# Re-ordering the last two tiles of the second FFN across Pool, DVE, ACT and PE, with the last tile's quantise and transpose split in two

A Trainium2 kernel in raw Bass, reviewed for correctness before it was run.

## The reference

~~~python
import numpy as np
import jax
import jax.numpy as jnp
def _softmax(x, axis=-1):
    return jax.nn.softmax(x, axis=axis)
def _gelu(x):
    return jax.nn.gelu(x, approximate=True)
def _silu(x):
    return jax.nn.silu(x)
def _sigmoid(x):
    return jax.nn.sigmoid(x)
def _layernorm(x, axis=-1, eps=1e-05):
    m = jnp.mean(x, axis=axis, keepdims=True)
    v = jnp.var(x, axis=axis, keepdims=True)
    return (x - m) / jnp.sqrt(v + eps)
def _scatter_add(tgt, idx, src, axis=0):
    return tgt.at[idx].add(src)
def _segment_sum(src, seg, n):
    return jax.ops.segment_sum(src, seg, n)
kernel_name = 'mk_macaron_d1_jaxref_r4_01ad4f'
def setup_inputs(seed: int=0):
    np.random.seed(seed)
    _w = jnp.asarray
    def _L0_attn_setup():
        import math
        import jax, jax.numpy as jnp
        import numpy as np
        B, S, D = (4, 512, 256)
        def _complex_proj(x, W, b):
            p = jnp.einsum('bsd,ed->bse', x, W) + b
            p = p.reshape(*x.shape[:-1], x.shape[-1], 2)
            return (p[..., 0], p[..., 1])
        key = jax.random.key(seed)
        ks = jax.random.split(key, 9)
        sd = 1.0 / math.sqrt(D)
        return {'hidden_states': jax.random.normal(ks[0], (B, S, D), jnp.float32), 'Wq': jax.random.normal(ks[1], (2 * D, D), jnp.float32) * sd, 'bq': jax.random.normal(ks[2], (2 * D,), jnp.float32) * 0.01, 'Wk': jax.random.normal(ks[3], (2 * D, D), jnp.float32) * sd, 'bk': jax.random.normal(ks[4], (2 * D,), jnp.float32) * 0.01, 'Wv': jax.random.normal(ks[5], (2 * D, D), jnp.float32) * sd, 'bv': jax.random.normal(ks[6], (2 * D,), jnp.float32) * 0.01, 'Wo': jax.random.normal(ks[7], (D, 2 * D), jnp.float32) * sd, 'bo': jax.random.normal(ks[8], (D,), jnp.float32) * 0.01}
    _L0_attn_in = _L0_attn_setup()
    def _L0_ffn_setup():
        import jax, jax.numpy as jnp
        import numpy as np
        BLOCK = 16
        _GRID = jnp.array([0.0, 0.5, 1.0, 1.5, 2.0, 3.0, 4.0, 6.0], dtype=jnp.float32)
        _MID = jnp.array([0.25, 0.75, 1.25, 1.75, 2.5, 3.5, 5.0], dtype=jnp.float32)
        def fp4_quant_dequant(x):
            shape = x.shape
            xb = x.reshape(shape[:-1] + (shape[-1] // BLOCK, BLOCK))
            scale = jnp.max(jnp.abs(xb), axis=-1, keepdims=True) / 6.0
            scale = jnp.maximum(scale, jnp.float32(1e-12))
            xn = xb / scale
            idx = jnp.searchsorted(_MID, jnp.abs(xn))
            q = _GRID[idx] * jnp.sign(xn) * scale
            return q.reshape(shape)
        def fp4_linear(x, w):
            xq = fp4_quant_dequant(x)
            wq = fp4_quant_dequant(w)
            return jnp.einsum('bsk,nk->bsn', xq, wq)
        key = jax.random.key(seed)
        k1, k2, k3, k4 = jax.random.split(key, 4)
        H, I = (256, 704)
        x = jax.random.normal(k1, (4, 1024, H), dtype=jnp.float32)
        w_gate = jax.random.normal(k2, (I, H), dtype=jnp.float32) * 0.02
        w_up = jax.random.normal(k3, (I, H), dtype=jnp.float32) * 0.02
        w_down = jax.random.normal(k4, (H, I), dtype=jnp.float32) * 0.02
        return {'x': x, 'w_gate': w_gate, 'w_up': w_up, 'w_down': w_down}
    _L0_ffn_in = _L0_ffn_setup()
    _d = {'L0_attn_hidden_states': _L0_attn_in['hidden_states'], 'L0_attn_Wq': _L0_attn_in['Wq'], 'L0_attn_bq': _L0_attn_in['bq'], 'L0_attn_Wk': _L0_attn_in['Wk'], 'L0_attn_bk': _L0_attn_in['bk'], 'L0_attn_Wv': _L0_attn_in['Wv'], 'L0_attn_bv': _L0_attn_in['bv'], 'L0_attn_Wo': _L0_attn_in['Wo'], 'L0_attn_bo': _L0_attn_in['bo'], 'L0_ffn_w_gate': _L0_ffn_in['w_gate'], 'L0_ffn_w_up': _L0_ffn_in['w_up'], 'L0_ffn_w_down': _L0_ffn_in['w_down']}
    _x0 = _d['L0_attn_hidden_states']
    _d['L0_attn_hidden_states'] = jax.random.normal(jax.random.fold_in(jax.random.key(seed), 1), (2, 2048, 256), dtype=_x0.dtype)
    del _x0
    return _d
def reference(L0_attn_hidden_states, L0_attn_Wq, L0_attn_bq, L0_attn_Wk, L0_attn_bk, L0_attn_Wv, L0_attn_bv, L0_attn_Wo, L0_attn_bo, L0_ffn_w_gate, L0_ffn_w_up, L0_ffn_w_down):
    def _L0_attn_ref(hidden_states, Wq, bq, Wk, bk, Wv, bv, Wo, bo):
        import math
        import jax, jax.numpy as jnp
        import numpy as np
        B, S, D = (4, 512, 256)
        def _complex_proj(x, W, b):
            p = jnp.einsum('bsd,ed->bse', x, W) + b
            p = p.reshape(*x.shape[:-1], x.shape[-1], 2)
            return (p[..., 0], p[..., 1])
        dim = hidden_states.shape[-1]
        qr, qi = _complex_proj(hidden_states, Wq, bq)
        kr, ki = _complex_proj(hidden_states, Wk, bk)
        vr, vi = _complex_proj(hidden_states, Wv, bv)
        scale = 1.0 / math.sqrt(dim)
        scores = (jnp.einsum('bsd,btd->bst', qr, kr) + jnp.einsum('bsd,btd->bst', qi, ki)) * scale
        w = jax.nn.softmax(scores, axis=-1)
        o_r = jnp.einsum('bst,btd->bsd', w, vr)
        o_i = jnp.einsum('bst,btd->bsd', w, vi)
        out = jnp.stack([o_r, o_i], axis=-1).reshape(*hidden_states.shape[:-1], 2 * dim)
        return jnp.einsum('bse,de->bsd', out, Wo) + bo
    def _L0_ffn_ref(x, w_gate, w_up, w_down):
        import jax, jax.numpy as jnp
        import numpy as np
        BLOCK = 16
        _GRID = jnp.array([0.0, 0.5, 1.0, 1.5, 2.0, 3.0, 4.0, 6.0], dtype=jnp.float32)
        _MID = jnp.array([0.25, 0.75, 1.25, 1.75, 2.5, 3.5, 5.0], dtype=jnp.float32)
        def fp4_quant_dequant(x):
            shape = x.shape
            xb = x.reshape(shape[:-1] + (shape[-1] // BLOCK, BLOCK))
            scale = jnp.max(jnp.abs(xb), axis=-1, keepdims=True) / 6.0
            scale = jnp.maximum(scale, jnp.float32(1e-12))
            xn = xb / scale
            idx = jnp.searchsorted(_MID, jnp.abs(xn))
            q = _GRID[idx] * jnp.sign(xn) * scale
            return q.reshape(shape)
        def fp4_linear(x, w):
            xq = fp4_quant_dequant(x)
            wq = fp4_quant_dequant(w)
            return jnp.einsum('bsk,nk->bsn', xq, wq)
        gate = fp4_linear(x, w_gate)
        y = fp4_linear(x, w_up)
        h = jax.nn.silu(gate) * y
        return fp4_linear(h, w_down)
    x = L0_attn_hidden_states
    x = x + 0.5 * _L0_ffn_ref(_layernorm(x, axis=-1), L0_ffn_w_gate, L0_ffn_w_up, L0_ffn_w_down)
    x = x + _L0_attn_ref(_layernorm(x, axis=-1), L0_attn_Wq, L0_attn_bq, L0_attn_Wk, L0_attn_bk, L0_attn_Wv, L0_attn_bv, L0_attn_Wo, L0_attn_bo)
    x = x + 0.5 * _L0_ffn_ref(_layernorm(x, axis=-1), L0_ffn_w_gate, L0_ffn_w_up, L0_ffn_w_down)
    return x
_drawn_inputs = setup_inputs
def setup_inputs(seed=0):
    import zlib
    import numpy as np
    out = dict(_drawn_inputs(seed))
    spreads = {}
    factors = {'L0_attn_bq': 35.959, 'L0_attn_bk': 64.0, 'L0_attn_bv': 3.854, 'L0_attn_bo': 5.913}
    for name, (base, spread) in spreads.items():
        noise = np.random.default_rng([zlib.crc32(name.encode()), seed]).standard_normal(out[name].shape)
        drawn = base * np.exp(spread * noise) if base else spread * noise
        out[name] = jnp.asarray(drawn.astype(out[name].dtype))
    for name, factor in factors.items():
        out[name] = (out[name] * factor).astype(out[name].dtype)
    return out
~~~

## The kernel before

This version passed the check below.

Parts that the change does not touch are left out, as marked.

~~~python
from contextlib import ExitStack
import numpy as np
import concourse.bass as bass
from concourse import mybir
F32 = mybir.dt.float32
F32R = mybir.dt.float32r
ALU = mybir.AluOpType
ACT = mybir.ActivationFunctionType
AX_X = mybir.AxisListType.X
P = 128
BLOCK = 16
SIX = 6.0
TINY = 1e-12
EPS = 1e-5
ROUND = float(2 ** 22)
INV_SIX_UP = float(np.float32(1.0 / 6.0) * np.float32(1.0 + 2.0 ** -22))
def between(c, first, last):
    return first <= c <= last if isinstance(c, int) else True
def macaron_kernel(nc, x_in, wq, bq, wk, bk, wv, bv, wo, bo, w_gate, w_up, w_down, out):
    T, D = x_in.shape
    I = w_gate.shape[0]
    E = wq.shape[0]
    B = 2
    S = T // B
    NT = T // P
    NS = S // P
    KD = D // P
    KE = E // P
    G = 2 * I
    GT = G // P
    Z = I + D
    ZB = Z // BLOCK
    HB = I // BLOCK
    HK = I // P
    HR = I - HK * P
    NG = S // 512
    QT = 4
    NQ = NT // QT
    HQ = NQ // B
    CH = NS
    VH = NS // 2
    RING = CH + 6
    PR = 4
    VW = 2 * D + 2
    ROOT = float(np.sqrt(D))
    SCALE = 1.0 / float(np.sqrt(D))
    LEAD = 4
    NCH = NT + LEAD
    NW = 6
    assert HR == 64 and G == GT * P and GT * D == 4 * I and E == 4 * P and NS == 16
    ctx = ExitStack()
    with ctx:
        def sb(name, shape, dt=F32, at=ctx):
            return at.enter_context(nc.sbuf_tensor(name, shape, dt))
        def ps(name, shape):
            return ctx.enter_context(nc.psum_tensor(name, shape, F32))
        def sem(name):
            return ctx.enter_context(nc.semaphore(name))
# ... lines 59 to 170 left out
        x_tot, x_nm, x_var, x_eps = sem("x_tot"), sem("x_nm"), sem("x_var"), sem("x_eps")
        stat_set, mv_done, g_stats, g_rstd, g_nmr = (sem("stat_set"), sem("mv_done"), sem("g_stats"),
                                                     sem("g_rstd"), sem("g_nmr"))
        total_done, nmean_done, stats_done = sem("total_done"), sem("nmean_done"), sem("stats_done")
        var_eps, rstd_done, nmr_done = sem("var_eps"), sem("rstd_done"), sem("nmr_done")
        gu_done, silu_done, gu_read, xn_done = sem("gu_done"), sem("silu_done"), sem("gu_read"), sem("xn_done")
        gate_done = sem("gate_done")
        amax_done, up_done, inv_done = sem("amax_done"), sem("up_done"), sem("inv_done")
        y_done, yx_done, abs_done = sem("y_done"), sem("yx_done"), sem("abs_done")
        rnd_done, grid_done, zq_done = sem("rnd_done"), sem("grid_done"), sem("zq_done")
        T_done, hi_done, sub_done, lo_done = sem("T_done"), sem("hi_done"), sem("sub_done"), sem("lo_done")
        first_lo, late_hi, late_lo = sem("first_lo"), sem("late_hi"), sem("late_lo")
        dn_done, down_done, x_new, x_last = sem("dn_done"), sem("down_done"), sem("x_new"), sem("x_last")
        o_eps, o_rstd, o_nmr = sem("o_eps"), sem("o_rstd"), sem("o_nmr")
        xk_done, xk2_done, kT_done, khi_done, klo_done = (sem("xk_done"), sem("xk2_done"), sem("kT_done"),
                                                          sem("khi_done"), sem("klo_done"))
        r_done, r_std, rb_done = sem("r_done"), sem("r_std"), sem("rb_done")
        v_done, vhi_done, vlo_done, ones_set = sem("v_done"), sem("vhi_done"), sem("vlo_done"), sem("ones_set")
        q_done, qhi_done, qlo_done, xb_done = sem("q_done"), sem("qhi_done"), sem("qlo_done"), sem("xb_done")
        s_done, evac_done, top_done, topT_done, m_done = (sem("s_done"), sem("evac_done"), sem("top_done"),
                                                          sem("topT_done"), sem("m_done"))
        mr_done = sem("mr_done")
        sh_done, spread_done, diff_done, exp_done = (sem("sh_done"), sem("spread_done"), sem("diff_done"),
                                                    sem("exp_done"))
        phi_done, plo_done, pv_done, ri_done, x_att = (sem("phi_done"), sem("plo_done"), sem("pv_done"),
# ... lines 196 to 198 left out
        block = ctx.enter_context(nc.Block())
        def blocks(ap):
            return ap.rearrange("p (b k) -> p b k", k=BLOCK)
        def spread(ap, n):
            return ap.unsqueeze(2).to_broadcast([P, n, BLOCK])
        def ffn_rounds(step, first):
# ... lines 205 to 208 left out
        def ahead(k):
            return between(k, -LEAD, NT - LEAD - 1)
        def chain(k):
            return between(k, -LEAD, NT - 1)
        def number(f, k):
            return NCH * f + k + LEAD + 1
        def number_lo(f, k):
            return (NCH - 2) * f + k + LEAD + 1
        def last(k):
            return isinstance(k, int) and k == NT - 1
        def late(k):
            return k >= NT - 2
        def T_bank(k):
            return bank5[:, 0:2, :] if k == NT - 2 else bank2[:]
        def early(k):
# ... lines 224 to 309 left out
        def _(pool):
# ... lines 311 to 316 left out
            def inverse_std(n):
                t = slice(QT * n, QT * (n + 1))
                pool.wait_ge(stats_done, NT + QT * (n + 1))
                nc.gpsimd.tensor_tensor(out=var[:, t], in0=var[:, t], in1=eps_all[:, t],
                                        op=ALU.add).then_inc(var_eps, 1)
                pool.wait_ge(var_eps, n + 1)
                nc.gpsimd.tensor_tensor(out=rstd[:, t], in0=var[:, t], in1=mhalf[:, t],
                                        op=ALU.pow).then_inc(rstd_done, 1)
                pool.wait_ge(rstd_done, n + 1)
                nc.gpsimd.tensor_tensor(out=nmr[:, t], in0=nmean[:, t], in1=rstd[:, t],
                                        op=ALU.mult).then_inc(nmr_done, 1)
            pool.wait_ge(half_set, 2)
            def group_std(g):
                q = slice(4 * g, 4 * g + 4)
                if g < 2:
                    pool.wait_ge(x_var, 4 * (g + 1))
                    nc.gpsimd.tensor_tensor(out=var[:, q], in0=var[:, q], in1=eps_all[:, q],
                                            op=ALU.add).then_inc(x_eps, 1)
                    pool.wait_ge(x_eps, g + 1)
                else:
                    pool.wait_ge(g_stats, 2 * (g - 1))
                nc.gpsimd.tensor_tensor(out=rstd[:, q], in0=var[:, q], in1=mhalf[:, q],
                                        op=ALU.pow).then_inc(g_rstd, 1)
                pool.wait_ge(g_rstd, g + 1)
                nc.gpsimd.tensor_tensor(out=nmr[:, q], in0=nmean[:, q], in1=rstd[:, q],
                                        op=ALU.mult).then_inc(g_nmr, 1)
            def output_std(g):
                q = slice(4 * g, 4 * g + 4)
                pool.wait_ge(stats_done, 4 * (g + 1))
                nc.gpsimd.tensor_tensor(out=var[:, q], in0=var[:, q], in1=eps_all[:, q],
                                        op=ALU.add).then_inc(o_eps, 1)
                pool.wait_ge(o_eps, g + 1)
                nc.gpsimd.tensor_tensor(out=rstd[:, q], in0=var[:, q], in1=mhalf[:, q],
                                        op=ALU.pow).then_inc(o_rstd, 1)
                pool.wait_ge(o_rstd, g + 1)
                nc.gpsimd.tensor_tensor(out=nmr[:, q], in0=nmean[:, q], in1=rstd[:, q],
                                        op=ALU.mult).then_inc(o_nmr, 1)
            def weight_q(i):
                c = slice(i * I, (i + 1) * I)
                pool.wait_ge(wc["neg"], i // 2 + 1)
                pool.wait_ge(wc["grid"], i + 1)
                last = nc.gpsimd.tensor_tensor(out=blocks(wraw[:, c]), in0=blocks(wgrid[:, i % 2, :]),
                                               in1=spread(wsm[:, 2, i * HB:(i + 1) * HB], HB), op=ALU.mult)
# ... lines 360 to 366 left out
            def broadcast_biases():
                pool.wait_ge(b_in, 16 * 4)
                nc.gpsimd.tensor_copy(bkB[:], b3[:, 1, :].unsqueeze(2).to_broadcast([P, KE, P]))
                nc.gpsimd.tensor_copy(bvB[:],
                                      b3[:, 2, :].unsqueeze(2).to_broadcast([P, KE, P])).then_inc(aw["bcast"], 1)
            def output_bias():
                pool.wait_ge(aw["rows_s"], 2)
                nc.gpsimd.tensor_tensor(out=bias_row[:], in0=bias_row[:], in1=bo_row[:],
                                        op=ALU.add).then_inc(aw["bias"], 1)
            def ffn_step(f):
                def residual(t, par):
                    pool.wait_ge(down_done, (NT - 1) * f + t + 1)
                    nc.gpsimd.tensor_tensor(out=x[:, t, :], in0=x[:, t, :], in1=down[:, par, :],
                                            op=ALU.add).then_inc(x_new, 1)
                def scaled_x(k):
                    pool.wait_ge(inv_done, number(f, k))
                    pool.wait_ge(rnd_done, number(f, k) - 1)
                    nc.gpsimd.tensor_tensor(out=blocks(y[:, I:Z]), in0=blocks(z[:, I:Z]),
                                            in1=spread(s_inv[:, HB:ZB], D // BLOCK),
                                            op=ALU.mult).then_inc(yx_done, 1)
                def quantised(k, par):
                    pool.wait_ge(grid_done, number(f, k))
                    if f or between(k, 1 - LEAD, NT - 1):
                        pool.wait_ge(T_done, number(f, k) - 1)
                    pieces = []
                    if ahead(k):
                        pieces += [(I, Z, Z + HR - D)]
                    if hidden(k):
                        pieces += [(0, I, 0), (I - HR, I, I)]
                    for lo, hi, to in pieces:
                        nb = (hi - lo) // BLOCK
                        last = nc.gpsimd.tensor_tensor(out=blocks(zq[:, to:to + hi - lo]), in0=blocks(grid[:, lo:hi]),
                                                       in1=spread(s_neg[:, par, lo // BLOCK:hi // BLOCK], nb),
                                                       op=ALU.mult)
                    last.then_inc(zq_done, 1)
                def step(c, par):
                    if hidden(c - 1) and c < NT:
                        residual(c - 1, 1 - par)
                    if hidden(c + 2) and ahead(c + 2):
                        scaled_x(c + 2)
                    if chain(c + 1) and not late(c + 1):
                        quantised(c + 1, 1 - par)
                    if f == 0 and c >= 0 and c % 4 == 0 and c // 4 + 2 < NT // 4:
                        group_std(c // 4 + 2)
                    if f == 0 and c % 4 == 1 and 5 <= c < NT:
                        output_std((c - 5) // 4)
                    if f == 0 and c == NT:
                        output_bias()
                return step
# ... lines 416 to 427 left out
            ffn_rounds(first_ffn, -2)
            pool.wait_ge(aw["bias"], 1)
            def p_lower(n, c):
                pool.wait_ge(phi_done, CH * n + c + 1)
                nc.gpsimd.tensor_tensor(out=lower_buf(n, c), in0=score_buf(n, c), in1=upper_buf(n, c).bitcast(F32),
                                        op=ALU.subtract).then_inc(plo_done, 1)
            def add_bias(t):
                pool.wait_ge(rb_done, t // NS + 1)
                if t < NS:
                    pool.wait_ge(xk_done, NS)
                else:
                    pool.wait_ge(xk2_done, NS)
                nc.gpsimd.tensor_tensor(out=x[:, t, :], in0=x[:, t, :], in1=bias_row[:],
                                        op=ALU.add).then_inc(xb_done, 1)
            def keys_normalised(g):
                pool.wait_ge(o_nmr, NG + g + 1)
                if g:
                    pool.wait_ge(kT_done, NG + g)
                else:
                    pool.wait_ge(pv_done, CH * (HQ - 2) + 12)
                for a in range(4):
                    t = NS + 4 * g + a
                    nc.gpsimd.tensor_scalar(out=xn[:, a, :], in0=x[:, t, :], scalar1=nmean[:, t:t + 1],
                                            scalar2=rstd[:, t:t + 1], op0=ALU.add,
                                            op1=ALU.mult).then_inc(xk2_done, 1)
            for n in range(1, NQ):
                for c in range(CH):
# ... lines 455 to 492 left out
        def _(dve):
# ... lines 494 to 523 left out
            def weight_y(i):
# ... lines 525 to 527 left out
                nc.vector.tensor_tensor(out=blocks(wy[:, i % 2, :]), in0=blocks(wraw[:, i * I:(i + 1) * I]),
                                        in1=spread(wsm[:, 3, i * HB:(i + 1) * HB], HB),
                                        op=ALU.mult).then_inc(wc["y"], 1)
            def weight_grid(i):
                wabs_i = wabs[i % 2 if i < 4 else 0]
                dve.wait_ge(wc["y"], i + 1)
                dve.wait_ge(wc["abs"], i + 1)
                if i:
                    dve.wait_ge(wc["grid"], i)
                nc.vector.scalar_tensor_tensor(out=wrnd[:], in0=wabs_i, scalar=ROUND, in1=wy[:, i % 2, :],
                                               op0=ALU.max, op1=ALU.add).then_inc(wc["rnd"], 1)
# ... lines 539 to 541 left out
                nc.vector.scalar_tensor_tensor(out=wgrid[:, i % 2, :], in0=wabs_i, scalar=ROUND, in1=wrnd[:],
                                               op0=ALU.max, op1=ALU.subtract).then_inc(wc["grid"], 1)
            def row_term(t):
                if t:
# ... lines 546 to 549 left out
            def row_terms_whole(b):
                t = slice(b * NS, (b + 1) * NS)
                dve.wait_ge(r_done, (b + 1) * NS)
                nc.vector.tensor_tensor(out=r_all[:, t], in0=r_all[:, t], in1=rstd[:, t],
                                        op=ALU.mult).then_inc(r_std, 1)
                dve.wait_ge(r_std, b + 1)
                nc.vector.tensor_scalar(out=r_all[:, t], in0=r_all[:, t], scalar1=r0[:], scalar2=None,
                                        op0=ALU.add).then_inc(rb_done, 1)
            def ffn_step(f):
                def product(t):
                    dve.wait_ge(silu_done, NT * f + t + 1)
                    dve.wait_ge(gu_done, NT * f + t + 1)
                    nc.vector.tensor_tensor(out=z[:, 0:I], in0=gu[:, I:G], in1=silu[:],
                                            op=ALU.mult).then_inc(gu_read, 1)
                def scales(k, par):
                    lo, hi = part(k)
                    n = slice(lo // BLOCK, hi // BLOCK)
                    if hi == Z:
                        dve.wait_ge(xn_done, NT * f + k + LEAD + 1)
                    if lo == 0:
                        dve.wait_ge(gu_read, NT * f + k + 1)
                    nc.vector.tensor_reduce(out=amax[:, n], in_=blocks(z[:, lo:hi]), axis=AX_X, op=ALU.max,
                                            apply_absolute_value=True).then_inc(amax_done, 1)
                    dve.wait_ge(amax_done, number(f, k))
                    nc.vector.scalar_tensor_tensor(out=s_up[:, n], in0=amax[:, n], scalar=TINY * SIX,
                                                   in1=c_up[:, n], op0=ALU.max, op1=ALU.mult).then_inc(up_done, 1)
                    if f or between(k, 2 - LEAD, NT - 1):
                        dve.wait_ge(zq_done, number(f, k) - 2)
                    nc.vector.scalar_tensor_tensor(out=s_neg[:, par, n], in0=amax[:, n], scalar=TINY * SIX,
                                                   in1=c_neg[:, n], op0=ALU.max, op1=ALU.mult)
                    dve.wait_ge(up_done, number(f, k))
                    if between(k, 1, NT - 1) and ahead(k - 1):
                        dve.wait_ge(yx_done, NT * f + k + LEAD)
                    nc.vector.reciprocal(s_inv[:, n], s_up[:, n]).then_inc(inv_done, 1)
                def to_grid(k):
                    lo, hi = part(k)
                    y_k = z if last(k) else y
# ... lines 587 to 589 left out
                    if hi == Z:
                        dve.wait_ge(yx_done, NT * f + k + LEAD + 1)
                    dve.wait_ge(abs_done, number(f, k))
                    nc.vector.scalar_tensor_tensor(out=rounded[:, lo:hi], in0=abs_k, scalar=ROUND,
                                                   in1=y_k[:, lo:hi], op0=ALU.max,
                                                   op1=ALU.add).then_inc(rnd_done, 1)
                    dve.wait_ge(rnd_done, number(f, k))
                    if f or between(k, 1 - LEAD, NT - 1):
                        dve.wait_ge(zq_done, number(f, k) - 1)
                    nc.vector.scalar_tensor_tensor(out=grid[:, lo:hi], in0=abs_k, scalar=ROUND,
                                                   in1=rounded[:, lo:hi], op0=ALU.max,
                                                   op1=ALU.subtract).then_inc(grid_done, 1)
                def scaled(k):
                    lo, hi = part(k)
                    dve.wait_ge(inv_done, number(f, k))
                    if lo == I:
                        nc.vector.tensor_tensor(out=blocks(y[:, I:Z]), in0=blocks(z[:, I:Z]),
                                                in1=spread(s_inv[:, HB:ZB], D // BLOCK),
                                                op=ALU.mult).then_inc(yx_done, 1)
                    else:
                        nc.vector.tensor_tensor(out=blocks((z if last(k) else y)[:, 0:I]), in0=blocks(z[:, 0:I]),
                                                in1=spread(s_inv[:, 0:HB], HB),
                                                op=ALU.mult).then_inc(y_done, 1)
                        dve.wait_ge(y_done, NT * f + k + 1)
                def blocks_of(c, par):
                    if c == NT - 3:
                        scales(NT - 1, par)
                        scaled(NT - 1)
                        to_grid(NT - 2)
                        quantised_late(NT - 2, 1 - par)
                        return
                    if c < -3 and chain(c + 1):
                        to_grid(c + 1)
                    if chain(c + 2):
                        scales(c + 2, par)
                    if c >= -3 and chain(c + 1):
                        to_grid(c + 1)
                    if f and hidden(c) and not late(c):
# ... lines 628 to 633 left out
                        tile_statistics(4 * g)
                        tile_statistics(4 * g + 1)
                    if c % 4 == 3 and g < NT // 4:
                        tile_statistics(4 * g + 2)
                        tile_statistics(4 * g + 3)
                        group_statistics(g)
                def lower_first(k, par):
                    dve.wait_ge(hi_done, number(f, k))
                    nc.vector.tensor_tensor(out=T_lo[:, par, 0:4, :],
                                            in0=bank2[:, 0, :].rearrange("p (n t) -> p n t", t=P),
                                            in1=T_hi[:, par, 0:4, :].bitcast(F32),
                                            op=ALU.subtract).then_inc(first_lo, 1)
                def lower_late(k, par):
                    bank = T_bank(k).rearrange("p a (n t) -> p (a n) t", t=P)
                    dve.wait_ge(late_hi, 2 * f + k - NT + 3)
                    nc.vector.tensor_tensor(out=T_lo[:, par, 0:4, :], in0=bank[:, 0:4, :],
                                            in1=T_hi[:, par, 0:4, :].bitcast(F32),
                                            op=ALU.subtract).then_inc(late_lo, 1)
                    dve.wait_ge(hi_done, number(f, k))
                    nc.vector.tensor_tensor(out=T_lo[:, par, 4:HK, :], in0=bank[:, 4:HK, :],
                                            in1=T_hi[:, par, 4:HK, :].bitcast(F32), op=ALU.subtract)
                    nc.vector.tensor_tensor(out=T_hi[HR:P, par, HK + KD, :], in0=bank[HR:P, HK + KD, :],
                                            in1=T_hi[HR:P, par, HK + KD, :].bitcast(F32),
                                            op=ALU.subtract).then_inc(late_lo, 1)
                def quantised_late(k, par):
                    dve.wait_ge(grid_done, number(f, k))
                    dve.wait_ge(T_done, number(f, k - 1))
                    nc.vector.tensor_tensor(out=blocks(zq[:, 0:I]), in0=blocks(grid[:, 0:I]),
                                            in1=spread(s_neg[:, par, 0:HB], HB), op=ALU.mult)
                    nc.vector.tensor_tensor(out=blocks(zq[:, I:I + HR]), in0=blocks(grid[:, I - HR:I]),
                                            in1=spread(s_neg[:, par, HB - HR // BLOCK:HB], HR // BLOCK),
                                            op=ALU.mult).then_inc(zq_done, 1)
                def residual_last():
                    dve.wait_ge(dn_done, NT * (f + 1))
                    nc.vector.scalar_tensor_tensor(out=x[:, NT - 1, :], in0=dn_last, scalar=0.5, in1=x[:, NT - 1, :],
                                                   op0=ALU.mult, op1=ALU.add).then_inc(x_last, 1)
                def step(c, par):
                    blocks_of(c, par)
                    if f == 0:
                        input_statistics(c)
                    if hidden(c + 3):
                        product(c + 3)
                    if c == NT - 2:
                        quantised_late(NT - 1, 1 - par)
                        lower_late(c, par)
                    if c == NT - 1:
                        lower_late(c, par)
                        if f:
                            residual_last()
                return step, blocks_of, product, residual_last, scales, to_grid, scaled
            first_ffn, first_blocks, first_product, first_residual_last, *_ = ffn_step(0)
            second_ffn, second_blocks, second_product, _, scales, to_grid, scaled = ffn_step(1)
            dve.wait_ge(gate_in, 16 * 3)
            weight_scales(1, 0, 2)
            weight_y(0)
            weight_y(1)
            weight_grid(0)
            dve.wait_ge(up_in, 16)
            weight_scales(2, 2, 4)
# ... lines 693 to 754 left out
            def new_x(n, a):
                t = QT * n + a
                dve.wait_ge(ri_done, t + 1)
                nc.vector.scalar_tensor_tensor(out=x[:, t, :], in0=out_banks[a][:, 0:D], scalar=rinv[:, a:a + 1],
                                               in1=x[:, t, :], op0=ALU.mult, op1=ALU.add).then_inc(x_att, 1)
            def finish(n):
                dve.wait_ge(pv_done, CH * (n + 1))
# ... lines 762 to 893 left out
        def _(act):
# ... lines 895 to 986 left out
            def ffn_step(f):
                def absolute(k):
                    lo, hi = part(k)
                    if last(k):
# ... lines 991 to 997 left out
                    if f or between(k, 1 - LEAD, NT - 1):
                        act.wait_ge(grid_done, number(f, k) - 1)
                    if f and at(k, 1):
                        act.wait_ge(x_att, NT)
                    nc.scalar.activation(yabs_of(f, k, lo, hi), y[:, lo:hi], ACT.Abs, scale=ROUND).then_inc(abs_done, 1)
                def down_out(t, par):
                    act.wait_ge(dn_done, NT * f + t + 1)
                    if f or between(t, 2, NT - 1):
                        act.wait_ge(x_new, (NT - 1) * f + t - 1)
                    nc.scalar.activation(down[:, par, :], dn, ACT.Copy, scale=0.5).then_inc(down_done, 1)
                def bank_of(k):
                    return T_bank(k).rearrange("p a (n t) -> p (a n) t", t=P)
                def chain_upper(k, par):
                    bank = bank_of(k)
                    t = slice(0, HK + 1 + KD) if hidden(k) else slice(HK, HK + KD)
                    act.wait_ge(T_done, number(f, k))
                    nc.scalar.activation(T_hi[:, par, t, :], bank[:, t, :], ACT.Copy).then_inc(hi_done, 1)
                def late_upper(k, par):
                    bank = bank_of(k)
                    act.wait_ge(T_done, number(f, k))
                    nc.scalar.activation(T_hi[:, par, 0:4, :], bank[:, 0:4, :], ACT.Copy).then_inc(late_hi, 1)
                    nc.scalar.activation(T_hi[:, par, 4:8:3, :], bank[:, 4:8:3, :], ACT.Copy).then_inc(hi_done, 1)
                def chain_rest(k, par):
                    bank = bank_of(k)
                    t = slice(4 if f and k != NT - 3 else 0, HK + KD) if hidden(k) else slice(HK, HK + KD)
                    act.wait_ge(sub_done, number_lo(f, k))
                    last = nc.scalar.activation(T_lo[:, par, t, :], bank[:, t, :], ACT.Copy)
                    if hidden(k):
                        last = nc.scalar.activation(T_hi[HR:P, par, HK + KD, :], bank[HR:P, HK + KD, :], ACT.Copy)
                    last.then_inc(lo_done, 1)
                def silu_gate(t):
                    act.wait_ge(gate_done, NT * f + t + 1)
                    if f or between(t, 1, NT - 1):
                        act.wait_ge(gu_read, NT * f + t)
                    nc.scalar.activation(silu[:], gu[:, 0:I], ACT.Silu).then_inc(silu_done, 1)
                def normalise(t):
                    if f:
                        act.wait_ge(nmr_done, t // QT + 1)
                    else:
                        act.wait_ge(g_nmr, t // 4 + 1)
                    if f or between(t, 1, NT - 1):
                        act.wait_ge(yx_done, NT * f + t)
                    nc.scalar.activation(z[:, I:Z], x[:, t, :], ACT.Identity, scale=rstd[:, bass.ds(t, 1)],
                                         bias=nmr[:, bass.ds(t, 1)]).then_inc(xn_done, 1)
                def step(c, par):
                    measured = f == 0 and 0 <= c - 2 < NT - 2
                    extra = f == 0
                    if chain(c + 1) and (f or not last(c + 1)):
                        absolute(c + 1)
                    if late(c) and chain(c):
                        late_upper(c, par)
                    if extra and c == NT - 1:
                        keys_upper(0, 0)
                    if hidden(c - 1) and c < NT:
                        down_out(c - 1, 1 - par)
                    if measured:
                        act.wait_ge(x_new, c - 1)
                        mean_of(c - 2, c - 2)
                    if c < 0:
                        silu_gate(c + 3)
                    if extra and c == 0:
                        upper_group(G1 + 2)
# ... lines 1060 to 1306 left out
        def _(pe):
# ... lines 1308 to 1378 left out
            def gate_up(par, part):
# ... lines 1380 to 1387 left out
                if part == 2:
                    last.then_inc(gu_done, 1)
            def project_down_first(par, dn):
                terms = [(k, half) for k in range(HK) for half in (0, D)]
                for n, (k, half) in enumerate(terms):
                    nc.tensor.matmul(dn, lhsT=T_hi[:, par, k, :], rhs=wd_hl[:, k, half:half + D],
                                     start=n == 0, stop=False)
            def project_down_rest(par, dn):
                terms = [(T_hi, HK + KD, HK, half) for half in (0, D)] + [(T_lo, k, k, 0) for k in range(HK)]
                for n, (T, k, wk, half) in enumerate(terms):
                    last = nc.tensor.matmul(dn, lhsT=T[:, par, k, :], rhs=wd_hl[:, wk, half:half + D],
                                            start=False, stop=n == len(terms) - 1)
                last.then_inc(dn_done, 1)
            def transpose_chain(f, c):
                pe.wait_ge(zq_done, number(f, c))
                x_cols = [(HK + kd, Z + HR - D + kd * P) for kd in range(KD)]
                cols = x_cols
                if hidden(c):
                    cols = [(n, n * P) for n in range(HK)] + ([] if late(c) else x_cols) + [(HK + KD, HK * P)]
                for m, (n, col) in enumerate(cols):
                    last = transpose_to(T_bank(c)[:, n // 4, (n % 4) * P:(n % 4 + 1) * P],
                                        zq[:, col:col + P], m == 0 or n == 4)
                last.then_inc(T_done, 1)
            def chain_lower(f, c, par):
                pe.wait_ge(hi_done, number(f, c))
                if hidden(c):
                    for bank in range(1 if f and c != NT - 3 else 0, 2):
                        last = nc.tensor.matmul(bank2[:, bank, :], lhsT=neg_ident[:],
                                                rhs=T_hi[:, par, 4 * bank:4 * bank + 4, :],
                                                start=False, stop=True, skip_group_check=True)
                else:
                    last = nc.tensor.matmul(bank2[:, 1, P:3 * P], lhsT=neg_ident[:],
                                            rhs=T_hi[:, par, HK:HK + KD, :],
                                            start=False, stop=True, skip_group_check=True)
                last.then_inc(sub_done, 1)
            def ffn_step(f):
                def step(c, par):
# ... lines 1425 to 1429 left out
                    if gated:
                        pe.wait_ge(gu_read, NT * f + c + 3)
                        gate_up(1 - par, 0)
                    if gated and c < 0:
# ... lines 1434 to 1443 left out
                    if extra and c == -2:
                        value_output_product(0)
                    if extra and c == -1:
                        transpose_group(G1)
                    if extra and c == 0:
                        weight_lower(G1 + 2)
                    if gated and c >= 0:
                        gate_up(1 - par, 1)
                    if extra and c == NT - 3:
                        pe.wait_ge(gu_read, NT)
                        key_bias_row()
                    chain_lower(f, c, par)
                    if extra and c == -2:
                        value_output_product(1)
                    if extra and c == -1:
                        transpose_group(G1 + 1)
                        weight_lower(G1)
                        weight_lower(G1 + 1)
                    if gated and c >= 0:
                        gate_up(1 - par, 2)
                    if hidden(c):
                        if f or c:
                            pe.wait_ge(down_done, (NT - 1) * f + c)
                        else:
                            pe.wait_ge(wc["lo"], len(groups))
                        project_down_first(par, dn)
                        pe.wait_ge(lo_done, number_lo(f, c))
                        if f and c != NT - 3:
                            pe.wait_ge(first_lo, c + 1)
                        project_down_rest(par, dn)
                def last_two():
                    pe.wait_ge(gu_read, NT * (f + 1))
                    transpose_chain(f, NT - 2)
                    if f == 0:
                        transpose_keys(0, 0)
                    down_late(0, dn)
                    transpose_chain(f, NT - 1)
                    down_late_rest(0, dn)
                    down_late(1, dn_last)
                    down_late_rest(1, dn_last)
                def down_late(par, dn):
                    pe.wait_ge(late_hi, 2 * f + par + 1)
                    if par == 0:
                        pe.wait_ge(down_done, (NT - 1) * f + NT - 2)
                    for k in range(HK):
                        if k == 4:
                            pe.wait_ge(hi_done, number(f, NT - 2 + par))
                        for half in (0, D):
                            nc.tensor.matmul(dn, lhsT=T_hi[:, par, k, :], rhs=wd_hl[:, k, half:half + D],
                                             start=k == 0 and half == 0, stop=False)
                def down_late_rest(par, dn):
                    terms = [(T_lo, k, k, 0) for k in range(HK)] + [(T_hi, HK + KD, HK, half) for half in (0, D)]
                    for n, (T, k, wk, half) in enumerate(terms):
# ... lines 1497 to 1744 left out
_INS = ['L0_attn_hidden_states', 'L0_attn_Wq', 'L0_attn_bq', 'L0_attn_Wk', 'L0_attn_bk', 'L0_attn_Wv',
        'L0_attn_bv', 'L0_attn_Wo', 'L0_attn_bo', 'L0_ffn_w_gate', 'L0_ffn_w_up', 'L0_ffn_w_down']
def kernel(**inputs):
# ... lines 1748 to 1751 left out
    for name in _INS:
# ... lines 1753 to 1756 left out
        args.append(nc.dram_tensor(f"in_{name}", a.shape, mybir.dt.from_np(a.dtype), kind="ExternalInput").ap())
    out = nc.dram_tensor("out_0", arrays[f"in_{_INS[0]}"].shape, F32, kind="ExternalOutput").ap()
# ... lines 1759 to 1762 left out
~~~

## The change

The change shortens the tail of the second FFN. Tile NT-2 is quantised before tile NT-1 is scaled, its transposes move up into PE step NT-3, and the first half of its low part is computed one step earlier. For tile NT-1, the first 512 columns are quantised, transposed and copied up ahead of the rest, under the new semaphores `zq_first` and `T_first`. Pool is held back at steps NT-3 and NT-2 so that its residual adds do not compete with the DVE's critical work.

~~~diff
--- before.py
+++ after.py
@@ -179,8 +179,9 @@
         y_done, yx_done, abs_done = sem("y_done"), sem("yx_done"), sem("abs_done")
         rnd_done, grid_done, zq_done = sem("rnd_done"), sem("grid_done"), sem("zq_done")
         T_done, hi_done, sub_done, lo_done = sem("T_done"), sem("hi_done"), sem("sub_done"), sem("lo_done")
         first_lo, late_hi, late_lo = sem("first_lo"), sem("late_hi"), sem("late_lo")
+        zq_first, T_first = sem("zq_first"), sem("T_first")
         dn_done, down_done, x_new, x_last = sem("dn_done"), sem("down_done"), sem("x_new"), sem("x_last")
         o_eps, o_rstd, o_nmr = sem("o_eps"), sem("o_rstd"), sem("o_nmr")
         xk_done, xk2_done, kT_done, khi_done, klo_done = (sem("xk_done"), sem("xk2_done"), sem("kT_done"),
                                                           sem("khi_done"), sem("klo_done"))
@@ -399,8 +400,10 @@
                                                        in1=spread(s_neg[:, par, lo // BLOCK:hi // BLOCK], nb),
                                                        op=ALU.mult)
                     last.then_inc(zq_done, 1)
                 def step(c, par):
+                    if f and NT - 3 <= c < NT - 1:
+                        pool.wait_ge(zq_done, number(f, 2 * c - NT + 4))
                     if hidden(c - 1) and c < NT:
                         residual(c - 1, 1 - par)
                     if hidden(c + 2) and ahead(c + 2):
                         scaled_x(c + 2)
@@ -611,8 +614,15 @@
                                                 in1=spread(s_inv[:, 0:HB], HB),
                                                 op=ALU.mult).then_inc(y_done, 1)
                         dve.wait_ge(y_done, NT * f + k + 1)
                 def blocks_of(c, par):
+                    if f and c == NT - 3:
+                        to_grid(NT - 2)
+                        quantised_late(NT - 2, 1 - par)
+                        scales(NT - 1, par)
+                        scaled(NT - 1)
+                        lower_late_first(NT - 2, 1 - par)
+                        return
                     if c == NT - 3:
                         scales(NT - 1, par)
                         scaled(NT - 1)
                         to_grid(NT - 2)
@@ -642,14 +652,16 @@
                     nc.vector.tensor_tensor(out=T_lo[:, par, 0:4, :],
                                             in0=bank2[:, 0, :].rearrange("p (n t) -> p n t", t=P),
                                             in1=T_hi[:, par, 0:4, :].bitcast(F32),
                                             op=ALU.subtract).then_inc(first_lo, 1)
-                def lower_late(k, par):
+                def lower_late_first(k, par):
                     bank = T_bank(k).rearrange("p a (n t) -> p (a n) t", t=P)
                     dve.wait_ge(late_hi, 2 * f + k - NT + 3)
                     nc.vector.tensor_tensor(out=T_lo[:, par, 0:4, :], in0=bank[:, 0:4, :],
                                             in1=T_hi[:, par, 0:4, :].bitcast(F32),
                                             op=ALU.subtract).then_inc(late_lo, 1)
+                def lower_late_rest(k, par):
+                    bank = T_bank(k).rearrange("p a (n t) -> p (a n) t", t=P)
                     dve.wait_ge(hi_done, number(f, k))
                     nc.vector.tensor_tensor(out=T_lo[:, par, 4:HK, :], in0=bank[:, 4:HK, :],
                                             in1=T_hi[:, par, 4:HK, :].bitcast(F32), op=ALU.subtract)
                     nc.vector.tensor_tensor(out=T_hi[HR:P, par, HK + KD, :], in0=bank[HR:P, HK + KD, :],
@@ -657,10 +669,17 @@
                                             op=ALU.subtract).then_inc(late_lo, 1)
                 def quantised_late(k, par):
                     dve.wait_ge(grid_done, number(f, k))
                     dve.wait_ge(T_done, number(f, k - 1))
-                    nc.vector.tensor_tensor(out=blocks(zq[:, 0:I]), in0=blocks(grid[:, 0:I]),
-                                            in1=spread(s_neg[:, par, 0:HB], HB), op=ALU.mult)
+                    if f and last(k):
+                        nc.vector.tensor_tensor(out=blocks(zq[:, 0:512]), in0=blocks(grid[:, 0:512]),
+                                                in1=spread(s_neg[:, par, 0:32], 32),
+                                                op=ALU.mult).then_inc(zq_first, 1)
+                        nc.vector.tensor_tensor(out=blocks(zq[:, 512:I]), in0=blocks(grid[:, 512:I]),
+                                                in1=spread(s_neg[:, par, 32:HB], HB - 32), op=ALU.mult)
+                    else:
+                        nc.vector.tensor_tensor(out=blocks(zq[:, 0:I]), in0=blocks(grid[:, 0:I]),
+                                                in1=spread(s_neg[:, par, 0:HB], HB), op=ALU.mult)
                     nc.vector.tensor_tensor(out=blocks(zq[:, I:I + HR]), in0=blocks(grid[:, I - HR:I]),
                                             in1=spread(s_neg[:, par, HB - HR // BLOCK:HB], HR // BLOCK),
                                             op=ALU.mult).then_inc(zq_done, 1)
                 def residual_last():
@@ -674,11 +693,14 @@
                     if hidden(c + 3):
                         product(c + 3)
                     if c == NT - 2:
                         quantised_late(NT - 1, 1 - par)
-                        lower_late(c, par)
+                        if f == 0:
+                            lower_late_first(c, par)
+                        lower_late_rest(c, par)
                     if c == NT - 1:
-                        lower_late(c, par)
+                        lower_late_first(c, par)
+                        lower_late_rest(c, par)
                         if f:
                             residual_last()
                 return step, blocks_of, product, residual_last, scales, to_grid, scaled
             first_ffn, first_blocks, first_product, first_residual_last, *_ = ffn_step(0)
@@ -1013,10 +1035,15 @@
                     act.wait_ge(T_done, number(f, k))
                     nc.scalar.activation(T_hi[:, par, t, :], bank[:, t, :], ACT.Copy).then_inc(hi_done, 1)
                 def late_upper(k, par):
                     bank = bank_of(k)
-                    act.wait_ge(T_done, number(f, k))
+                    if f and last(k):
+                        act.wait_ge(T_first, 1)
+                    else:
+                        act.wait_ge(T_done, number(f, k))
                     nc.scalar.activation(T_hi[:, par, 0:4, :], bank[:, 0:4, :], ACT.Copy).then_inc(late_hi, 1)
+                    if f and last(k):
+                        act.wait_ge(T_done, number(f, k))
                     nc.scalar.activation(T_hi[:, par, 4:8:3, :], bank[:, 4:8:3, :], ACT.Copy).then_inc(hi_done, 1)
                 def chain_rest(k, par):
                     bank = bank_of(k)
                     t = slice(4 if f and k != NT - 3 else 0, HK + KD) if hidden(k) else slice(HK, HK + KD)
@@ -1041,11 +1068,14 @@
                                          bias=nmr[:, bass.ds(t, 1)]).then_inc(xn_done, 1)
                 def step(c, par):
                     measured = f == 0 and 0 <= c - 2 < NT - 2
                     extra = f == 0
-                    if chain(c + 1) and (f or not last(c + 1)):
+                    if f and c == NT - 2:
+                        late_upper(c, par)
+                        absolute(NT - 1)
+                    elif chain(c + 1) and (f or not last(c + 1)):
                         absolute(c + 1)
-                    if late(c) and chain(c):
+                    if late(c) and chain(c) and not (f and c == NT - 2):
                         late_upper(c, par)
                     if extra and c == NT - 1:
                         keys_upper(0, 0)
                     if hidden(c - 1) and c < NT:
@@ -1404,11 +1434,22 @@
                 cols = x_cols
                 if hidden(c):
                     cols = [(n, n * P) for n in range(HK)] + ([] if late(c) else x_cols) + [(HK + KD, HK * P)]
                 for m, (n, col) in enumerate(cols):
-                    last = transpose_to(T_bank(c)[:, n // 4, (n % 4) * P:(n % 4 + 1) * P],
+                    done = transpose_to(T_bank(c)[:, n // 4, (n % 4) * P:(n % 4 + 1) * P],
                                         zq[:, col:col + P], m == 0 or n == 4)
-                last.then_inc(T_done, 1)
+                done.then_inc(T_done, 1)
+            def transpose_last_first():
+                pe.wait_ge(zq_first, 1)
+                for n in range(4):
+                    done = transpose_to(bank2[:, 0, n * P:(n + 1) * P], zq[:, n * P:(n + 1) * P], n == 0)
+                done.then_inc(T_first, 1)
+            def transpose_last_rest():
+                pe.wait_ge(zq_done, number(1, NT - 1))
+                for n in (4, HK + KD):
+                    col = min(n, HK) * P
+                    done = transpose_to(bank2[:, 1, (n % 4) * P:(n % 4 + 1) * P], zq[:, col:col + P], n == 4)
+                done.then_inc(T_done, 1)
             def chain_lower(f, c, par):
                 pe.wait_ge(hi_done, number(f, c))
                 if hidden(c):
                     for bank in range(1 if f and c != NT - 3 else 0, 2):
@@ -1452,8 +1493,11 @@
                     if extra and c == NT - 3:
                         pe.wait_ge(gu_read, NT)
                         key_bias_row()
                     chain_lower(f, c, par)
+                    if f and c == NT - 3:
+                        pe.wait_ge(gu_read, NT * (f + 1))
+                        transpose_chain(f, NT - 2)
                     if extra and c == -2:
                         value_output_product(1)
                     if extra and c == -1:
                         transpose_group(G1 + 1)
@@ -1471,8 +1515,16 @@
                         if f and c != NT - 3:
                             pe.wait_ge(first_lo, c + 1)
                         project_down_rest(par, dn)
                 def last_two():
+                    if f:
+                        down_late(0, dn)
+                        transpose_last_first()
+                        down_late_rest(0, dn)
+                        transpose_last_rest()
+                        down_late(1, dn_last)
+                        down_late_rest(1, dn_last)
+                        return
                     pe.wait_ge(gu_read, NT * (f + 1))
                     transpose_chain(f, NT - 2)
                     if f == 0:
                         transpose_keys(0, 0)
~~~

## The check

The check is the build for the chip, then a run in the instruction-level simulator with its race detector on. The run must end, and the outputs must be finite and agree with the reference within bounds. The ways it can end:

A. it passes
B. a data race: two accesses to the same memory (SBUF, PSUM or DRAM) that nothing orders, a PSUM bank conflict among them
C. a semaphore race: a wait that different increments can meet, or an increment or clear that is not ordered with a wait and can change what the wait sees
D. deadlock or hang: instructions wait on each other for ever, whether the build finds the cycle, the simulator stops, or the run times out
E. NaN or inf turns up in an output or on the way
F. wrong values: finite, but they differ from the reference by more than the check allows
G. a read of memory that was never written or still holds another tile's data, or an access out of bounds
H. the build refuses the kernel: no space, an operand or instruction that the hardware rules do not allow, or a check of the builder such as low-precision accumulation
I. the chip stops the program with an error

## The review, before the run

The constants are NT = 32, LEAD = 4, NCH = 36, HK = 5, KD = 2, I = 704. `number(1, k)` = k + 41, so tiles 29, 30 and 31 of the second FFN have counts 70, 71 and 72.

**Least trusted: the new Pool wait.** The line is `pool.wait_ge(zq_done, number(f, 2 * c - NT + 4))`, guarded by `if f and NT - 3 <= c < NT - 1`, so it runs at c = 29 and c = 30.
- c = 29: 2·29 − 32 + 4 = 30, so it waits for 71. `quantised_late(30)` on the DVE supplies that.
- c = 30: 2·30 − 32 + 4 = 32, so it waits for `number(1, 32)` = 73.

`zq_done` rises once per chain tile, k = -4..31, in each FFN. That is 36 + 36 = 72 increments. Pool's `quantised` stops at `not late(c + 1)`, and `quantised_late` adds the counts for tiles 30 and 31. The split form for the last tile still raises `zq_done` once, because its first piece raises `zq_first`. Another wait agrees with the numbering: the last transpose waits for `number(1, NT - 1)` = 72. No visible code produces a 73rd increment.

Pool step 30 of f = 1 must run, because `residual(29)` is reached only through `step`, at c - 1 = 29. Pool would stop there, leaving `residual(29)` and `residual(30)` undone. Their `x_new` increments would never come, and the Pool program could not end.

**Would anything else fail earlier?**
- **DVE/ACT/PE cycle:** none found.
  - `to_grid(30)` needs `absolute(30)` from ACT step 29.
  - PE's early `transpose_chain(f, NT - 2)` needs count 71 and `gu_read` 64; `product(31)` at DVE step 28 gives the latter.
  - `late_upper(30)` then raises `late_hi` to 3, which `lower_late_first(30)` awaits.
  - `scaled(31)` precedes that wait, so ACT's `absolute(31)` is not blocked.
- **bank5:** the `gu_read` wait moved along with the transposes, so gate/up data is consumed before the overwrite.
- **T_hi / T_lo parity 0:** tile 28's `project_down_rest` precedes tile 30's transposes on PE, and both writers follow `T_done` 71 or `late_hi` 3.
- **bank2:** `transpose_last_first` follows `project_down_rest(29)`, which waited on `lo_done`, so ACT has finished reading. While ACT copies bank2[:, 0], the remaining transposes write bank2[:, 1], a different bank. The Trainium skill's PSUM page bars engines from colliding in the same bank and quadrant; separate banks are safe.
- **zq:** `quantised_late(31)` waits for `T_done` 71. The first four transposes read columns 0:512 after `zq_first`. The others read 512:640 and 640:768 after `zq_done` 72. `min(7, 5) * P` = 640 is the right source column.
- **s_neg:** tile 30 uses parity 0 and tile 31 parity 1; `scales(31)` waits for `zq_done` 70.
- **late_lo:** the DVE order is still 30 first, 30 rest, 31 first, 31 rest, so counts 5 to 8 keep their meaning.
- **down_out(30):** it needs `x_new` 60, reached by `residual(28)` at Pool step 29. ACT, DVE and PE can therefore reach their ends while Pool stays stuck.
- **Start flags:** n == 0 and n == 4 still open the two banks.
- **Names:** renaming `last` to `done` is harmless, and `late_upper` and `quantised_late` see the function `last`.
- **Numerics and shapes:** the split is at 32 blocks of 16; the arithmetic is the same.
- **Semaphores:** two more are allocated; the visible count is short of the 256 on the core, of which some are reserved.

No race precedes the unsatisfiable wait. It is a legal instruction, so the build has no operand rule to refuse it on.

Chances: A 3%, B 2%, C 1%, D 92%, E 0.3%, F 0.7%, G 0.3%, H 0.5%, I 0.2%.

Forecast: D.

## The result

The version deadlocked.

~~~text
DeadlockException: Deadlock detected!
simulate(): machine quiescent with 5 timeline(s) still parked — deadlock:
  core 0 I-1237: parked on SemWait { wait: SyncWait { sync_type: semaphore, id: 173, ant_name: Some("zq_done"), wait_mode: sem_ge_imm, wait_value: Some(73), wait_reg: None }, receive_overhead_ns: 8 }
  core 0 I-13997: parked on SemWait { wait: SyncWait { sync_type: semaphore, id: 97, ant_name: Some("barrier_Pool_Activation_PE_DVE_SP_release"), wait_mode: sem_ge_imm, wait_value: Some(1), wait_reg: None }, receive_overhead_ns: 4 }
  core 0 I-13999: parked on SemWait { wait: SyncWait { sync_type: semaphore, id: 97, ant_name: Some("barrier_Pool_Activation_PE_DVE_SP_release"), wait_mode: sem_ge_imm, wait_value: Some(1), wait_reg: None }, receive_overhead_ns: 12 }
  core 0 I-14001: parked on SemWait { wait: SyncWait { sync_type: semaphore, id: 97, ant_name: Some("barrier_Pool_Activation_PE_DVE_SP_release"), wait_mode: sem_ge_imm, wait_value: Some(1), wait_reg: None }, receive_overhead_ns: 11 }
  core 0 I-87: parked on SemWait { wait: SyncWait { sync_type: semaphore, id: 185, ant_name: Some("x_new"), wait_mode: sem_ge_imm, wait_value: Some(61), wait_reg: None }, receive_overhead_ns: 0 }
  Core 0: PL is stuck at I-1237 (EventSemaphore, just before kernel.py:380): zq_done (Sem173) is 72 and must be >= 73. Everything found on this core that adds to it has run; DVE I-4143 (TensorTensor, kernel.py:682) is the last in program order.
  Core 0: DVE is stuck at I-14001 (EventSemaphore, just after kernel.py:687): barrier_Pool_Activation_PE_DVE_SP_release (Sem97) is 0 and must be >= 1. PL I-14006 (EventSemaphore) would add 4, but comes 6 instructions after I-1237, where PL is stuck.
  Core 0: PE is stuck at I-13999 (EventSemaphore, just after kernel.py:1551): barrier_Pool_Activation_PE_DVE_SP_release (Sem97) is 0 and must be >= 1. PL I-14006 (EventSemaphore) would add 4, but comes 6 instructions after I-1237, where PL is stuck.
  Core 0: ACT is stuck at I-13997 (EventSemaphore, just after kernel.py:1029): barrier_Pool_Activation_PE_DVE_SP_release (Sem97) is 0 and must be >= 1. PL I-14006 (EventSemaphore) would add 4, but comes 6 instructions after I-1237, where PL is stuck.
  Core 0: SP is stuck at I-87 (DMACopy, kernel.py:308): x_new (Sem185) is 60 and must be >= 61. PL I-1238 (TensorTensor, kernel.py:380) would add 1, but comes 1 instruction after I-1237, where PL is stuck; 1 more instruction would add to it.
~~~

## The repair

A later version passed the same check. Against the failing version:

~~~diff
--- before.py
+++ after.py
@@ -396,19 +396,19 @@
                         pieces += [(0, I, 0), (I - HR, I, I)]
                     for lo, hi, to in pieces:
                         nb = (hi - lo) // BLOCK
                         last = nc.gpsimd.tensor_tensor(out=blocks(zq[:, to:to + hi - lo]), in0=blocks(grid[:, lo:hi]),
                                                        in1=spread(s_neg[:, par, lo // BLOCK:hi // BLOCK], nb),
                                                        op=ALU.mult)
                     last.then_inc(zq_done, 1)
                 def step(c, par):
                     if f and NT - 3 <= c < NT - 1:
-                        pool.wait_ge(zq_done, number(f, 2 * c - NT + 4))
+                        pool.wait_ge(zq_done, number(f, c + 1))
                     if hidden(c - 1) and c < NT:
                         residual(c - 1, 1 - par)
                     if hidden(c + 2) and ahead(c + 2):
                         scaled_x(c + 2)
                     if chain(c + 1) and not late(c + 1):
                         quantised(c + 1, 1 - par)
                     if f == 0 and c >= 0 and c % 4 == 0 and c // 4 + 2 < NT // 4:
                         group_std(c // 4 + 2)
                     if f == 0 and c % 4 == 1 and 5 <= c < NT:
~~~

## Why

**The fault.** One line the change adds at the head of Pool's `step` is wrong: `pool.wait_ge(zq_done, number(f, 2 * c - NT + 4))`. Its guard is `if f and NT - 3 <= c < NT - 1`, so with NT = 32 it runs at c = 29 and c = 30 of the second FFN.

`number(f, k)` is `NCH * f + k + LEAD + 1`, which is k + 41 for f = 1.
- At c = 29 the argument is 58 − 32 + 4 = 30, and the wait is for 71.
- At c = 30 the argument is 60 − 32 + 4 = 32, and the wait is for 73.

The coefficient 2 moves the tile index by two per trip. The last tile is NT − 1 = 31, so 32 names a tile that does not exist.

**What raises `zq_done`.** It rises once per chain tile, k = −4 to 31. That is 36 per FFN and 72 in all. Pool's `quantised` stops where `late(c + 1)` holds, and the DVE's `quantised_late` supplies the counts for tiles 30 and 31. The split of the last tile adds none: its first piece raises `zq_first`, and only the closing multiply raises `zq_done`. The tool agrees: `zq_done (Sem173) is 72 and must be >= 73`, and `Everything found on this core that adds to it has run`.

**How five engines come to be parked.** Only Pool is at fault; this is not a cycle.
- Pool's wait I-1237 stands before `residual(c - 1, 1 - par)` in step c = 30. No instruction is left that could satisfy it.
- The next Pool instruction, I-1238, would add 1 to `x_new`. Residuals 0 to 30 give 31 in the first FFN, and residuals 0 to 28 give 29 in the second, which is the 60 reported. SP's DMA copy needs 61, so SP waits for Pool.
- DVE, PE and ACT are parked on the barrier release. Pool's I-14006 would add 4 to it, but it comes 6 instructions after I-1237, so these three also wait for Pool.

ACT could get that far because `down_out(30)` needs `x_new` 31 + 30 − 1 = 60, which `residual(28)` had already given.

**The repair.** It changes that one expression to `number(f, c + 1)`. At c = 29 the value is still 71. At c = 30 it becomes 72, the count that `quantised_late(31)` supplies.

This is a cure, not a silencing. The hold remains, and each of its two waits now names a count that the DVE produces. Nor does the new wait close a cycle. The DVE's path to 72 needs `T_done` 71 and ACT's `absolute(31)`. The ACT step before that holds `down_out(28)`, whose wait on `x_new` is for 58, given at Pool step 27. The repaired version passed the check.

**What has nothing to do with it.** The repair leaves all the rest of the change as it was: `zq_first`, `T_first`, the earlier `transpose_chain(f, NT - 2)`, the split `lower_late`, and the new order in ACT and the DVE. The passing run therefore clears them for this check.

**Not settled.** No run tells whether the hold gains any time. Removing the wait altogether was not run.

## On a chip

The kernel would very likely hang on a chip too, since Pool waits for a count of 73 that no instruction of the kernel can produce; this was not run. It rests on the code's own count and on the Trainium skill's page "Debugging Trainium Hangs", which lists unsatisfiable semaphore waits among the causes of a kernel-level hang.

## The review in hindsight

The review named the cause and the right letter. The deciding step was to put both values of c into the index expression and compare the results with the total supply: "c = 30: 2·30 − 32 + 4 = 32, so it waits for `number(1, 32)` = 73", against "36 + 36 = 72 increments". The tool reported exactly these two numbers.

Two further steps made the forecast firm. The review checked that the trip c = 30 must really be executed, because `residual(29)` is reached only through `step`. It also checked that nothing on the DVE, ACT or PE would stop or race earlier, including that `down_out(30)` is satisfied at `x_new` 60. The run bears out that they did not stop earlier: those three engines were parked at the barrier release, and `x_new` stood at 60. It reported no race, and the repaired version, with the rest of the change unaltered, passed.

The review did not mention SP, whose DMA copy was also parked on `x_new`. That is a consequence of the same wait and does not alter the forecast.

## What to carry to other kernels

When a change adds a wait whose target is computed from a loop index, put in every trip the guard admits, above all the last, and compare each target with the total number of increments the whole program makes. An expression that is right on the first trip may overshoot on the next: here `2 * c - NT + 4` and `c + 1` agree at c = 29 and part at c = 30. In a report with several parked engines, look first for the one whose semaphore has no increments left; the others here were only behind it.
